# A change to a kernel

A Trainium2 kernel in raw Bass. Each change is traced through the code before it is run; then its result is given, and at the end why.

## The inputs

The reference program's inputs, by name, type and shape:

~~~text
x: float32 [2, 1024, 256]
ctx_1024: float32 [2, 77, 256]
mask_Bx1xSxS2_bk1: bool [2, 1, 1024, 77]
mask_Bx1xSxS2_ik1: int32 [2, 1, 1024, 77]
mask_BxSxS2_ik1: int32 [2, 1024, 77]
mask_BxS2_bf1: bool [2, 77]
L0_xattn_Wq: float32 [256, 256]
L0_xattn_bq: float32 [256]
L0_xattn_Wk: float32 [256, 256]
L0_xattn_bk: float32 [256]
L0_xattn_Wv: float32 [256, 256]
L0_xattn_bv: float32 [256]
L0_xattn_Wo: float32 [256, 256]
L0_xattn_bo: float32 [256]
L0_ffn_gate_w: float32 [8, 256]
L0_ffn_gate_b: float32 [8]
L0_ffn_expert_w: float32 [8, 256, 256]
L0_ffn_expert_b: float32 [8, 256]
L1_xattn_wq: float32 [256, 256]
L1_xattn_wk: float32 [256, 256]
L1_xattn_wv: float32 [256, 256]
L1_xattn_wo: float32 [256, 256]
L1_xattn_bo: float32 [256]
L1_ffn_rhs: float32 [256, 256]
L2_xattn_gamma: float32 [256]
L2_xattn_beta: float32 [256]
L2_ffn_gate_weight: float32 [8, 256]
L2_ffn_e_score_correction_bias: float32 [8]
L2_ffn_gate_proj: float32 [8, 128, 256]
L2_ffn_up_proj: float32 [8, 128, 256]
L2_ffn_down_proj: float32 [8, 256, 128]
L3_xattn_Wq: float32 [256, 1024]
L3_xattn_Wk: float32 [256, 256]
L3_xattn_Wv: float32 [256, 256]
L3_xattn_Wo: float32 [1024, 256]
L3_xattn_rel_pos_bias: float32 [16, 768]
L3_ffn_router_w: float32 [256, 8]
L3_ffn_router_b: float32 [8]
L3_ffn_w1: float32 [8, 256, 1024]
L3_ffn_b1: float32 [8, 1024]
L3_ffn_w2: float32 [8, 1024, 256]
L3_ffn_b2: float32 [8, 256]
L3_ffn_ow1: float32 [256, 1024]
L3_ffn_ob1: float32 [1024]
L3_ffn_ow2: float32 [1024, 256]
L3_ffn_ob2: float32 [256]
~~~

## The kernel

This version passes the check below. Parts that the changes do not touch are left out, as marked.

~~~python
from contextlib import ExitStack
import numpy as np
import concourse.bass as bass
from concourse import mybir
P = 128
ALU = mybir.AluOpType
ACT = mybir.ActivationFunctionType
F32 = mybir.dt.float32
BF16 = mybir.dt.bfloat16
I32 = mybir.dt.int32
U32 = mybir.dt.uint32
U8 = mybir.dt.uint8
AX = mybir.AxisListType.X
ds = bass.ds
B, S, D = 2, 1024, 256
T = B * S
NT = T // P
XW = 260
# ... lines 19 to 21 left out
RW = 32
HALF = NT // 2
PAD = 4
KC = D // P
SK = 77
H = 16
HD = D // H
HPB = 6
ROWS = 32
# ... lines 31 to 33 left out
POS_HEAD = [half * 8 + HPR * r + j for r in range(GROUPS) for half in range(KC) for j in range(HPR)]
NEG = -float(2 ** 100)
EPS = 1e-5
NBLK = -(-H * SK // P)
VHEADS = 2 * HPR
VHEAD0 = [min(j * P // SK // HPR * HPR, H - VHEADS) for j in range(NBLK)]
VPART = 4
# ... lines 41 to 45 left out
def is_static(i):
    return isinstance(i, int)
def inside(i):
    return not is_static(i) or 0 <= i < NT
def wait(eng, sem, value):
    if not is_static(value) or value > 0:
        eng.wait_ge(sem, value)
def pipeline(eng, step, first, lo, hi, last, turn=2):
# ... lines 54 to 60 left out
class Chain:
    def __init__(self, eng, sem, per_turn=0):
        self.eng, self.sem, self.base, self.n = eng, sem, 0, 0
    def at(self, base):
        self.base, self.n = base, 0
    def __call__(self, ins):
        self.n += 1
        ins.then_inc(self.sem, 1)
        self.eng.wait_ge(self.sem, self.base + self.n)
# ... lines 70 to 73 left out
def sem(c, name):
    c.stage_sems.append(c.nc.alloc_semaphore(name=name))
    return c.stage_sems[-1]
def keep_warm(c, bank, n):
    for _ in range(n):
        c.nc.tensor.matmul(bank[:, :], c.identb[:, :], c.RQ[:, :, :].rearrange("p k n -> p (k n)"), start=True, stop=True)
# ... lines 80 to 132 left out
    nv = c.nc.vector
# ... lines 134 to 138 left out
    chain(nv.scalar_tensor_tensor(out=c.ve[:, :], in0=c.ve[:, :], scalar=0.25, in1=c.ve[:, :],
                                  op0=ALU.mult, op1=ALU.mult))
    chain(nv.scalar_tensor_tensor(out=c.ve[:, :], in0=c.rstd[:, :], scalar=1.0 / D, in1=c.ve[:, :],
                                  op0=ALU.mult, op1=ALU.add))
# ... lines 143 to 150 left out
def load_stage(c, d):
    nc = c.nc
    x_in = [sem(c, f"x_in{b}") for b in range(B)]
    (const_in, ident_in, R_in, ctx_in, chain_s, identb_ok, rq_ok, rT_ps, rsB_ps, cx_ok,
     cx_ps, zero_ok) = [sem(c, n) for n in ("const_in", "ident_in", "R_in", "ctx_in", "load_chain", "identb_ok", "rq_ok",
# ... lines 156 to 252 left out
def sp_attn16_inputs(c, sp, d, w):
    for k, name in enumerate(("Wk", "Wv", "Wq", "Wo")):
# ... lines 255 to 266 left out
def attn16(c, n, has_bias, scale, n_in):
    nc = c.nc
    L = f"a{n}_"
    KT = sb(c, L + "KT", [P, KC, B * SK])
    KB = sb(c, L + "KB", [P, KC, B, HPR, SK])
    VB = sb(c, L + "VB", [P, B, NBLK, VHEADS * HD])
    V = sb(c, L + "V", [SK, B, D])
    rden = [sb(c, L + f"rden{b}", [P, H]) for b in range(2)]
    vsel, maskT = c.vsel, c.maskT
    names = ("k_ps", "k_sb", "kb_ok", "v_ps", "v_sb", "vb_ps", "v_raw", "ve_ok", "std_ok", "rstd_ok", "chain",
             "ln_ok", "lnT_ps", "lnT_ok", "q_ps", "qT_ok", "s_ps", "mx_ok", "shiftA", "shiftB", "exp_ok", "den_ok", "rd_ok",
             "norm_ok", "pT_ps", "pT_ok", "pv_ps", "oT_ok", "y_ps", "y_used", "biased")
    (k_ps, k_sb, kb_ok, v_ps, v_sb, vb_ps, v_raw, ve_ok, std_ok, rstd_ok, chain_s,
     ln_ok, lnT_ps, lnT_ok, q_ps, qT_ok, s_ps, mx_ok, shiftA, shiftB, exp_ok, den_ok, rd_ok,
     norm_ok, pT_ps, pT_ok, pv_ps, oT_ok, y_ps, y_used, biased) = [sem(c, L + s) for s in names]
# ... lines 282 to 294 stand in the diff
            if n == 1:
                for b in range(2):
                    sp.wait_ge(c.masked_out[b], 16 * (NT // 2))
        @block.gpsimd
        def _(pool):
            pool.wait_ge(rstd_ok, 1)
            def layer_norm(i, b):
                wait(pool, lnT_ps, i - 1)
                nc.gpsimd.tensor_scalar(c.ln[b][:, :], xt(c, i), mean_of(c, i), rstd_of(c, i),
                                        ALU.subtract, ALU.mult).then_inc(ln_ok, 1)
            def output_bias(i):
                pool.wait_ge(ln_ok, i + 1)
                nc.gpsimd.tensor_tensor(xt(c, i), xt(c, i), c.bo[:, :], ALU.add).then_inc(biased, 1)
            def normalise(i, b):
                pool.wait_ge(rd_ok, i + 1)
                nc.gpsimd.tensor_tensor(heads(c.prob[b]), heads(c.prob[b]),
                                        rden[b][:, :].unsqueeze(2).to_broadcast([P, H, SK]),
                                        ALU.mult).then_inc(norm_ok, 1)
            layer_norm(0, 0)
            layer_norm(1, 1)
            layer_norm(2, 0)
# ... lines 316 to 322 stand in the diff
                    output_bias(t + 3)
        @block.vector
        def _(dve):
            chain = Chain(dve, chain_s)
            nv = nc.vector
            dve_variance(c, chain, ve_ok)
            dve.wait_ge(std_ok, 1)
            nv.reciprocal(c.rstd[:, :], c.std[:, :]).then_inc(rstd_ok, 1)
# ... lines 331 to 333 left out
            if has_bias:
                nv.tensor_tensor(V[:, :, :], src, c.bv[0:SK, :].unsqueeze(1).to_broadcast([SK, B, D]),
# ... lines 336 to 339 left out
            for k in range(KC):
                for b in range(B):
                    last = nv.tensor_tensor(KB[:, k, b, :, :],
                                            KT[:, k, b * SK:(b + 1) * SK].unsqueeze(1).to_broadcast([P, HPR, SK]),
                                            c.hmask[:, :].unsqueeze(2).to_broadcast([P, HPR, SK]), ALU.mult)
            last.then_inc(kb_ok, 1)
            for q in range(3):
                dve.wait_ge(vb_ps, q + 1)
                j0, j1 = q * VPART, min((q + 1) * VPART, NBLK)
                src = bank_vb[q][:, 0:(j1 - j0) * B * VHEADS * HD].rearrange("p (j b g e) -> p j b g e", b=B, g=VHEADS, e=HD)
                sel = vsel[:, j0 * VHEADS:j1 * VHEADS].rearrange("p (j g) -> p j g", g=VHEADS)
                for b in range(B):
                    last = nv.tensor_tensor(VB[:, b, j0:j1, :].rearrange("p j (g e) -> p j g e", e=HD), src[:, :, b],
                                            sel.unsqueeze(3).to_broadcast([P, j1 - j0, VHEADS, HD]), ALU.mult)
                last.then_inc(v_sb, 1)
            def step(t, b):
                if inside(t):
                    dve.wait_ge(s_ps, t + 1)
                    nv.reduce_max(c.mx[:, :].rearrange("p (r h) -> p r h", r=GROUPS),
                                  sview.rearrange("p r (h k) -> p r h k", k=SK), AX).then_inc(mx_ok, 1)
                    wait(dve, pT_ps, (t - 1) * PG)
                    dve.wait_ge(mx_ok, t + 1)
                    for u, done in ((0, shiftA), (1, shiftB)):
                        r = slice(2 * u, 2 * u + 2)
                        nv.tensor_tensor(c.prob[b].rearrange("p (r h k) -> p r h k", r=GROUPS, k=SK)[:, r],
                                         sview[:, r].rearrange("p r (h k) -> p r h k", k=SK),
                                         c.mx[:, :].rearrange("p (r h) -> p r h", r=GROUPS)[:, r].unsqueeze(3)
                                         .to_broadcast([P, 2, HPB4, SK]), ALU.subtract).then_inc(done, 1)
                if inside(t - 2):
                    dve.wait_ge(y_ps, t - 1)
                    dve.wait_ge(biased, t - 1)
# ... lines 371 to 377 stand in the diff
                    wait(dve, norm_ok, t - 1)
                    nv.reciprocal(rden[b][:, :], c.den[:, :]).then_inc(rd_ok, 1)
            pipeline(dve, step, 0, 4, NT - 2, NT + 2)
        @block.scalar
        def _(act):
# ... lines 383 to 385 left out
            for k in range(KC):
                if has_bias:
                    ins = na.activation(KT[:, k, :], bank_k[k][:, 0:B * SK], ACT.Identity, bias=c.bk[:, k:k + 1])
                else:
                    ins = na.activation(KT[:, k, :], bank_k[k][:, 0:B * SK], ACT.Copy)
                ins.then_inc(k_sb, 1)
            def lnT_copy(i, b):
                act.wait_ge(lnT_ps, i + 1)
                wait(act, q_ps, i - 1)
                na.activation(c.lnT[b][:, :], bank_t[:, 0:D], ACT.Copy).then_inc(lnT_ok, 1)
            def q_copy(i, b):
# ... lines 397 to 401 left out
                                            ACT.Identity, bias=c.bq[:, k:k + 1])
                else:
                    ins = na.activation(c.qT[b][:, :], bank_t[:, 0:D], ACT.Copy)
                ins.then_inc(qT_ok, 1)
# ... lines 406 to 412 stand in the diff
                    cols = slice(u * (H // 2) * SK, (u + 1) * (H // 2) * SK)
                    na.activation(c.prob[b][:, cols], c.prob[b][:, cols], ACT.Exp, scale=scale).then_inc(exp_ok, 1)
            def pT_copy(i, b):
# ... lines 416 to 422 stand in the diff
            lnT_copy(1, 1)
            def step(t, b):
                if inside(t - 2):
                    oT_copy(t - 2, b)
                if inside(t + 1):
                    q_copy(t + 1, 1 - b)
                if inside(t):
                    exps(t, b)
                if inside(t - 1):
                    pT_copy(t - 1, 1 - b)
                if inside(t + 2):
# ... lines 434 to 436 left out
        def _(pe):
# ... lines 438 to 470 left out
            def scores(i, b, q0):
# ... lines 472 to 477 left out
                for half in range(KC):
                    for r in range(GROUPS):
                        rows = slice(r * ROWS, (r + 1) * ROWS)
                        last = nt.matmul(sview[:, r, half * half_cols:(half + 1) * half_cols],
                                         c.qT[b][rows, half * P:(half + 1) * P],
                                         KB[rows, half, b, :, :].rearrange("p h k -> p (h k)"),
                                         start=False, stop=(half == KC - 1), skip_group_check=True)
                last.then_inc(s_ps, 1)
# ... lines 486 to 498 stand in the diff
                pe.wait_ge(pT_ok, i * PG + PG)
                for j, pair in PV_ORDER:
# ... lines 501 to 511 stand in the diff
                last.then_inc(y_ps, 1)
            lnT(0, 0)
            queries(0, 0)
            value_blocks()
            lnT(1, 1)
            pe.wait_ge(kb_ok, 1)
            def step(t, b):
                if inside(t):
                    q0 = b * S + (t // 2) * P if is_static(t) else t * (P // 2) + (b * S - b * (P // 2))
                    scores(t, b, q0)
                if inside(t - 2):
# ... lines 523 to 533 stand in the diff
            pipeline(pe, step, 0, 4, NT - 2, NT + 2)
def sems(c, prefix, *names):
    return {n: sem(c, prefix + n) for n in names}
NORM = ("router_in", "lgT_ps", "lgT_ok", "ve_ok", "std_ok", "chain", "ln_ok", "lnT_ps", "lnT_ok")
def dve_ln_all(c, dve, s, chain):
    dve_rstd(c, dve, chain, s["ve_ok"], s["std_ok"])
    nv = c.nc.vector
    rows = c.ln + c.qT
    for i in range(NT):
        wait(dve, s["lnT_ps"], i - 3)
        nv.tensor_scalar(rows[i % 4][:, :], xt(c, i), mean_of(c, i), rstd_of(c, i),
                         ALU.subtract, ALU.mult).then_inc(s["ln_ok"], 1)
T_BANKS = (4, 6, 7)
BACK_BANKS = (5, 6)
def pe_ln_all(c, pe, s, w, router_in):
    nt = c.nc.tensor
    rows = c.ln + c.qT
# ... lines 551 to 579 left out
def act_ln_all(c, act, s):
    act_std(c, act, s["ve_ok"], s["std_ok"])
    na = c.nc.scalar
    def logits_copy(u):
        act.wait_ge(s["lgT_ps"], u + 1)
        na.activation(c.prob_pair[0][:, u * 2 * P:(u + 1) * 2 * P], c.ps[u][:, 0:2 * P], ACT.Copy).then_inc(s["lgT_ok"], 1)
    for i in range(NT):
        act.wait_ge(s["lnT_ps"], i + 1)
        na.activation(lnT_tile(c, i), c.ps[T_BANKS[i % 3]][:, 0:D].rearrange("p (k n) -> p k n", k=KC),
                      ACT.Copy).then_inc(s["lnT_ok"], 1)
# ... lines 590 to 597 left out
    nv = c.nc.vector
# ... lines 599 to 605 left out
    nv = c.nc.vector
    m2 = c.m2[:, :]
    top1(c, chain, l, g, keep, tmp, m)
    chain(nv.scalar_tensor_tensor(out=l2, in0=keep, scalar=NEG, in1=l, op0=ALU.mult, op1=ALU.add))
# ... lines 610 to 613 left out
def moe0(c, d):
# ... lines 615 to 620 left out
    s = sems(c, "m0_", *NORM, "mask2_in", "w_in", "logits_ps", "max_ok", "exp_ok", "gates_ok", "gT_ps", "gT_ok", "tile_in",
# ... lines 622 to 625 left out
    rel_in = [sem(c, f"m0_rel_in{j}") for j in range(2)]
    masked_out = c.masked_out
    row_in, row_ok, masked_ok = sem(c, "m0_row_in"), sem(c, "m0_row_ok"), sem(c, "m0_masked_ok")
    gates = g8(c.gates)
    mraw2 = c.prob_pair[1][0:SK, 0:B * S].bitcast(I32)
    with nc.Block() as block:
        @block.sync
        def _(sp):
# ... lines 634 to 644 left out
            sp.dma_start(c.xd[:, :].rearrange("(p r) n -> p r n", p=P),
                         c.hole3[:, :].unsqueeze(1).to_broadcast([P, (E3 * CAP + OVX * P) // P, XW])).then_inc(c.holes, 16)
            part = XROWS // P // 8
            for j in range(8):
                sp.dma_start(c.xd2[j * part * P:(j + 1) * part * P, :].rearrange("(p r) n -> p r n", r=part),
                             c.hole[:, :].unsqueeze(1).to_broadcast([P, part, XW])).then_inc(c.holes, 16)
        @block.vector
        def _(dve):
# ... lines 653 to 662 left out
            nv.tensor_tensor(l, l, bc(c.m1[:, :], 8), ALU.subtract).then_inc(s["max_ok"], 1)
            dve.wait_ge(s["exp_ok"], 1)
# ... lines 665 to 668 left out
            def step(i, b):
# ... lines 670 to 684 left out
                nv.tensor_tensor(c.acc[0][:, :], c.ps[4][:, 0:D], c.acc[0][:, :], ALU.add).then_inc(s["y_used"], 1)
                dve.wait_ge(s["y_used"], i + 1)
# ... lines 687 to 701 left out
        def _(act):
            na = nc.scalar
            act_ln_all(c, act, s)
            def step(i, b):
                wait(act, s["bias_ps"], i - 1)
                na.activation(c.lnT[b][:, :].rearrange("p (k n) -> p k n", k=KC), lnT_tile(c, i),
                              ACT.Copy).then_inc(s["tile_in"], 1)
# ... lines 709 to 711 left out
            na.activation(c.lg[:, :], c.lg[:, :], ACT.Exp).then_inc(s["exp_ok"], 1)
            for q in range(4):
                act.wait_ge(s["gT_ps"], q + 1)
                na.activation(gT[:, q * 512:(q + 1) * 512], c.ps[4 + q][0:8, :], ACT.Copy).then_inc(s["gT_ok"], 1)
# ... lines 716 to 746 left out
        def _(pe):
# ... lines 748 to 758 left out
            def bias(i, b):
                pe.wait_ge(s["gT_ok"], i // 4 + 1)
                wait(pe, s["y_used"], i)
# ... lines 762 to 779 left out
WM_ORDER = (1, 2, 3, 0)
# ... lines 781 to 786 left out
HB, DH, G = 16, 64, 4
# ... lines 788 to 802 left out
OVX = OVB + 2
# ... lines 804 to 816 left out
ROUTED = [(0, HALF), (HALF, NT // 4), (HALF + NT // 4, NT // 4)]
# ... lines 818 to 832 left out
        self.before = c.acc[0][:, 2 * n:2 * n + m]
# ... lines 834 to 837 left out
def first_expert(c, dve, r, u, logits, chain, read, nth=1):
    nv = c.nc.vector
# ... lines 840 to 844 left out
    nv.tensor_tensor(lg.rearrange("p (g t e) -> p g t e", t=2, e=8),
                     logits.rearrange("p (t g e) -> p g t e", t=2, e=RW)[:, 0:n // 2, :, 0:8],
                     r.rb.unsqueeze(1).unsqueeze(1).to_broadcast([P, n // 2, 2, 8]), ALU.add).then_inc(read, 1)
# ... lines 848 to 855 left out
    nv = c.nc.vector
# ... lines 857 to 864 left out
    nv = c.nc.vector
# ... lines 866 to 870 left out
    before, rank8, over8 = (t[:, 0:n * 8] for t in (r.before, r.rank8, r.over8))
# ... lines 872 to 890 left out
    nt = c.nc.tensor
# ... lines 892 to 898 left out
def pe_logits_back(c, r, u, bank):
    rows = ROUTED[u][1] // 2 * RW
    for t in range(2):
        last = c.nc.tensor.transpose(bank[:, t * P:t * P + rows], r.lgT[u % 2][0:rows, t * P:(t + 1) * P], c.ident[0:rows, 0:rows])
    return last
def logits_copy(c, r, u, bank):
    rows = ROUTED[u][1] // 2 * RW
    return c.nc.scalar.activation(r.lgT[u % 2][0:rows, :], bank[0:rows, 0:2 * P], ACT.Copy)
def pe_ranks(c, r, u, bank):
    n, _, cols = group_of(u)
# ... lines 909 to 920 left out
def middle(c, d):
# ... lines 922 to 977 left out
    bank_rT, bank_y8, bank_pT = c.ps[0], c.ps[1], c.ps[5][0:SK, 0:2 * P]
# ... lines 979 to 1065 left out
    def _(dve):
        nv = nc.vector
# ... lines 1068 to 1320 left out
        chain(nv.scalar_tensor_tensor(out=gone[:, :], in0=owner[:, :], scalar=float(NT), in1=gone[:, :],
                                      op0=ALU.mult, op1=ALU.subtract))
# ... lines 1323 to 1325 left out
        for k in range(4):
            dve.wait_ge(s["wm_ps"], k + 1)
            for o in range(KC):
                cols = slice(WM_ORDER[k] * 512, (WM_ORDER[k] + 1) * 512)
# ... lines 1330 to 1383 left out
    def _(act):
        na = nc.scalar
# ... lines 1386 to 1406 left out
        def exps(p):
            act.wait_ge(s["nb_ok"], p + 1)
            wait(act, s["pT_ps"], p - 1)
            for i in (2 * p, 2 * p + 1):
                na.activation(c.prob[p % 2][:, i % 2 * SK:i % 2 * SK + SK], bank_s[p % 2][:, i % 2 * SK:i % 2 * SK + SK],
                              ACT.Exp, bias=nb[:, i:i + 1], scale=rstd["A"][:, i:i + 1],
                              accum_out=rsum[:, i:i + 1]).then_inc(s["exp_ok"], 1)
        def pT_copy(p):
            if p == 0:
                act.wait_ge(s["pz_ok"], 2)
            act.wait_ge(s["pT_ps"], p + 1)
            wait(act, s["pv_ps"], p - 1)
            na.activation(pTs[p % 2][0:SK, :], bank_pT, ACT.Copy).then_inc(s["pT_ok"], 1)
        def pv_copy(p):
            act.wait_ge(s["pv_ps"], p + 1)
            na.activation(c.lnk[:, 2 * p * D:2 * p * D + 2 * D], bank_vg, ACT.Copy).then_inc(s["pv_ok"], 1)
        def logits_copy(u):
            act.wait_ge(s["lg_ps"], u + 1)
            na.activation(lgT[u][:, :], bank_lg, ACT.Copy).then_inc(s["lgT_ok"], 1)
# ... lines 1426 to 1494 left out
        def bT_copy(b):
            act.wait_ge(s["bT_ps"], b + 1)
            wait(act, s["gu_ps"], b - 1)
            na.activation(xT[b % 2][:, :], c.ps[2 + b % 2][:, 0:D], ACT.Copy).then_inc(s["bT_ok"], 1)
# ... lines 1499 to 1503 left out
        def hT_copy(b):
            act.wait_ge(s["hT_ps"], b + 1)
            wait(act, s["y_ps"], b - 1)
            na.activation(hT[b % 2][:, :], c.ps[4 + b % 2][:, 0:P], ACT.Copy).then_inc(s["hT_ok"], 1)
# ... lines 1508 to 1534 left out
    def _(pe):
        nt = nc.tensor
# ... lines 1537 to 1569 left out
        def scores(p):
            pe.wait_ge(s["xT_ok"], 2 * p + 2)
            wait(pe, s["exp_ok"], 2 * p - 2)
# ... lines 1573 to 1580 left out
        def prob_transpose(p):
            pe.wait_ge(s["exp_ok"], 2 * p + 2)
            wait(pe, s["pT_ok"], p)
            if p == 0:
                pe.wait_ge(s["rw_set"], KC)
            for b in range(B):
                last = nt.transpose(bank_pT[:, b * P:(b + 1) * P], c.prob[p % 2][:, b * SK:(b + 1) * SK], c.ident[:, :])
            last.then_inc(s["pT_ps"], 1)
        def weighted_values(p):
            pe.wait_ge(s["pT_ok"], p + 1)
# ... lines 1591 to 1596 left out
            last.then_inc(s["pv_ps"], 1)
# ... lines 1598 to 1711 left out
        for n in range(8):
            b, m = n // 4, n % 4
            for o in range(2):
                rows = slice(o * DH, (o + 1) * DH)
                wait(pe, s["vw_ok"], 2 * n + o - 2)
                nt.matmul(bank_vw[(2 * n + o) % 3][0:SK, :], VT[rows, m, b * SK:(b + 1) * SK],
                          Wo3[rows, 2 * m:2 * m + 2, :].rearrange("p a n -> p (a n)"), start=True, stop=True).then_inc(s["vw_ps"], 1)
# ... lines 1719 to 1729 left out
        def transpose(b):
            k = b % RING
            pe.wait_ge(x_in[k], 16 * (b // RING + 1))
            wait(pe, s["bT_ok"], b - 1)
            for h in range(KC):
                last = nt.transpose(c.ps[2 + b % 2][:, h * P:(h + 1) * P], xb[:, k, h * P:(h + 1) * P], c.ident[:, :])
            last.then_inc(s["bT_ps"], 1)
# ... lines 1737 to 1743 left out
        def down(b, col):
            pe.wait_ge(s["hT_ok"], b + 1)
            wait(pe, s["y_ok"], b - 1)
            nt.matmul(c.ps[6 + b % 2][:, 0:D], hT[b % 2][:, :], WD[:, ds(col, D)], start=True, stop=True).then_inc(s["y_ps"], 1)
# ... lines 1748 to 1752 left out
        cols = {t: load_col(t) for t in range(2)}
        transpose(0)
        transpose(1)
        for t in range(NB2 + 2):
            if t < NB2:
                if t >= 2:
                    cols[t] = load_col(t)
                gate_up(t, cols[t])
            if t + 2 < NB2:
                transpose(t + 2)
            if t >= 2:
                down(t - 2, cols[t - 2])
            if 1 <= t <= NB2:
                hid_transpose(t - 1)
# ... lines 1767 to 1773 stand in the diff
    Wq, C, Sn, KB, VW = c.gWq, c.gC, c.gSn, c.gKB, c.gVW
    bias = [sb(c, f"g_bias{j}", [P, HB * SK]) for j in range(2)]
    t1, t2, qr = (sb(c, "g_" + n, [P, HB * DH]) for n in ("t1", "t2", "qr"))
    qT = [sb(c, f"g_qT{b}", [P, HB * DH]) for b in range(2)]
    rden = [sb(c, f"g_rden{b}", [P, HB]) for b in range(2)]
    s = sems(c, "g_", *NORM, "q_ps", "roped", "rope_ok", "qT_ps", "qT_ok", "s_ps",
             "vw0_in", "s_used", "shifted", "exp_ok", "rd_ok", "p_ok", "pT_ps", "pT_ok", "y_ps", "x_ok", "bias0_in", "bias1_in", "links",
             "vw1_in", "r_in", "r_ve_ok", "r_std_ok", "r_ln_ok", "r_lnT_ps", "r_lnT_ok", "r_lg_ps", "r_lgT_ok", "r_back_ps",
             "r_up_ok", "r_lg_read", "r_oh_ok", "r_pre_ps", "r_pre_read", "r_slot_ok")
    bias_in, vw_in = [s["bias0_in"], s["bias1_in"]], [s["vw0_in"], s["vw1_in"]]
    r, spare = Router(c), sb(c, "g_spare", [P, 1])
    tile = lambda t: TOKEN_ORDER[t]
    sview = c.psall[:, 0:3 * 512].rearrange("p (b n) -> p b n", b=3)
    qview = c.psall[:, 3 * 512:5 * 512].rearrange("p (h e) -> p h e", e=DH)
    ring = [c.ps[5], c.ps[6]]
# ... lines 1789 to 1794 stand in the diff
        def load_bias(t):
            sp.dma_start(bias[t % 2][:, :], c.mb_dram[tile(t) * P:(tile(t) + 1) * P, :]).then_inc(bias_in[t % 2], 16)
        def load_vw(b):
            sp.dma_start(VW[:, b, 0:NB - 1, :], c.vw_dram[b, 0:(NB - 1) * P, :].rearrange("(j p) n -> p j n", p=P)
                         ).then_inc(vw_in[b], 16)
            sp.dma_start(VW[0:LASTB, b, NB - 1, :], c.vw_dram[b, (NB - 1) * P:HB * SK, :]).then_inc(vw_in[b], 16)
# ... lines 1801 to 1814 left out
    def _(pool):
        ng = nc.gpsimd
        def step(t, q):
# ... lines 1818 to 1823 left out
            if t == NT - 2:
                pool.wait_ge(s["r_slot_ok"], 1)
                for k in range(3):
                    scatter_tile(c, r, k)
            if inside(t) and t < NT - 1:
                pool.wait_ge(s["rd_ok"], t + 1)
                ng.tensor_tensor(heads(c.prob[b]), heads(c.prob[b]),
                                 rden[b][:, :].unsqueeze(2).to_broadcast([P, HB, SK]), ALU.mult).then_inc(s["p_ok"], 1)
# ... lines 1832 to 1837 left out
    def _(dve):
        nv = nc.vector
        chain = Chain(dve, s["chain"])
        rows = [expert_rows(c, o) for o in range(2)]
# ... lines 1842 to 1852 left out
        def variance(v, done):
# ... lines 1854 to 1862 left out
            nv.tensor_scalar(c.ve[:, v], c.ve[:, v], EPS, None, ALU.add).then_inc(done, 1)
# ... lines 1864 to 1870 left out
        def layer_norm(i, b):
            wait(dve, s["lnT_ps"], i - 1)
            nv.tensor_scalar(c.ln[b][:, :], xt(c, tile(i)), mean_of(c, i), rstd_of(c, i),
                             ALU.subtract, ALU.mult).then_inc(s["ln_ok"], 1)
# ... lines 1875 to 1879 left out
        def rope(i, b):
# ... lines 1881 to 1886 left out
            bch = lambda ap: ap.unsqueeze(1).to_broadcast([P, HB, ap.shape[-1]])
# ... lines 1888 to 1894 left out
        links = Chain(dve, s["links"])
        def shift(t, q):
            b = q % 2
            p = heads(c.prob[b])
            dve.wait_ge(s["s_ps"], t + 1)
            dve.wait_ge(bias_in[b], 16 * (t // 2 + 1))
            wait(dve, s["pT_ps"], t * 3 - 3)
            n = HPB * SK
            nv.tensor_tensor(c.prob[b][:, 0:2 * n].rearrange("p (q n) -> p q n", q=2), sview[:, 0:2, 0:n],
                             bias[b][:, 0:2 * n].rearrange("p (q n) -> p q n", q=2), ALU.add)
            nv.tensor_tensor(c.prob[b][:, 2 * n:HB * SK], sview[:, 2, 0:4 * SK], bias[b][:, 2 * n:HB * SK],
# ... lines 1906 to 1925 stand in the diff
                u = (t - HALF) // 4
                _, ones8, _ = group_of(u)
                dve.wait_ge(s["r_std_ok"], u + 1)
                chain(nv.reciprocal(c.rstd[:, ones8], c.std[:, ones8]))
                for k in range(ones8.start, ones8.stop):
                    nv.tensor_scalar(c.lnk[:, k * D:(k + 1) * D], xt(c, tile(k)), mean_of(c, k), rstd_of(c, k),
                                     ALU.subtract, ALU.mult).then_inc(s["r_ln_ok"], 1)
            if t == HALF + 2:
# ... lines 1934 to 1940 left out
                nv.tensor_copy(r.onesb, c.ones[:, :]).then_inc(s["r_up_ok"], 1)
            if t == HALF + 6:
                row_statistics(c, 1)
            if t == HALF + 7:
                dve.wait_ge(s["r_back_ps"], 2)
                first_expert(c, dve, r, 1, c.ps[4][:, 0:2 * P], chain, s["r_lg_read"], 2).then_inc(s["r_oh_ok"], 1)
        def places(t):
            if t == LOGITS_AT:
                dve.wait_ge(s["r_back_ps"], 1)
                first_expert(c, dve, r, 0, c.ps[1][:, 0:2 * P], chain, s["r_lg_read"]).then_inc(s["r_oh_ok"], 1)
                first_slot(c, r, 0, chain)
            if t == RANKS_AT:
                dve.wait_ge(s["r_pre_ps"], 1)
                slots(c, dve, r, 0, c.ps[0], chain, s["r_pre_read"]).then_inc(s["r_slot_ok"], 1)
            if t == HALF + 7:
                first_slot(c, r, 1, chain)
                dve.wait_ge(s["r_pre_ps"], 2)
                slots(c, dve, r, 1, c.ps[0], chain, s["r_pre_read"], 2).then_inc(s["r_slot_ok"], 1)
        def step(t, q):
# ... lines 1960 to 1981 left out
            if t % 4 == 0 and inside(t + 7):
                variance(slice(*TILE_GROUPS[GROUP_OF[t + 7]]), s["ve_ok"])
# ... lines 1984 to 1989 left out
    def _(act):
        na = nc.scalar
        def deviation(k):
            v = slice(*TILE_GROUPS[k])
# ... lines 1994 to 1996 left out
        def lnT_copy(i, b):
            act.wait_ge(s["lnT_ps"], i + 1)
            wait(act, s["q_ps"], i - 1)
            na.activation(c.lnT[b][:, :], ring[1][:, 0:D], ACT.Copy).then_inc(s["lnT_ok"], 1)
        def qT_copy(i, b):
            wait(act, s["s_ps"], i - 1)
            for u in range(2):
# ... lines 2004 to 2011 stand in the diff
                act.wait_ge(s["pT_ps"], i * 3 + (u + 1))
                if u < 2:
                    ins = na.activation(c.pT[b][:, u * 512:(u + 1) * 512], ring[u][:, :], ACT.Copy)
                else:
                    na.activation(c.pT[b][:, 8 * P:9 * P], ring[0][:, 0:P], ACT.Copy)
                    ins = na.activation(c.pT[b][0:LASTB, 9 * P:10 * P], ring[0][0:LASTB, P:2 * P], ACT.Copy)
                ins.then_inc(s["pT_ok"], 1)
        def route(t):
            for k, bank in ROUTED_AT.get(t, ()):
                act.wait_ge(s["r_lnT_ps"], k + 1)
                na.activation(lnT_tile(c, k), c.ps[bank][:, 0:D].rearrange("p (k n) -> p k n", k=KC),
                              ACT.Copy).then_inc(s["r_lnT_ok"], 1)
# ... lines 2024 to 2026 left out
        def step(t, q):
# ... lines 2028 to 2031 left out
            if inside(t - 1):
# ... lines 2033 to 2053 left out
    def _(pe):
        nt = nc.tensor
        def lnT(i, b):
            pe.wait_ge(s["ln_ok"], i + 1)
            wait(pe, s["pT_ok"], i * 3 - 7)
# ... lines 2059 to 2069 left out
        def q_transpose(i, b):
            pe.wait_ge(s["rope_ok"], i + 1)
            for u in range(2):
                if u == 0:
                    wait(pe, s["pT_ok"], i * 3 - 3)
                else:
                    pe.wait_ge(s["lnT_ok"], min(i + 2, NT) if is_static(i) else i + 2)
# ... lines 2077 to 2080 left out
        def scores(t, b):
            pe.wait_ge(s["qT_ok"], t * 2 + 2)
            wait(pe, s["s_used"], t)
            for m in range(HB // 2):
                o = (m % 3) * 2 * SK
                last = nt.matmul(sview[:, m // 3, o:o + 2 * SK], qT[b][:, m * P:(m + 1) * P],
                          KB[:, t // HALF, m // 2, :, :].rearrange("p r k -> p (r k)"),
                          start=(m % 3 == 0), stop=(m % 3 == 2 or m == HB // 2 - 1), skip_group_check=True)
            last.then_inc(s["s_ps"], 1)
# ... lines 2090 to 2095 stand in the diff
                    pe.wait_ge(s["pT_ok"], i * 3 + 1)
                for j in range(4 * u, min(4 * u + 4, NB)):
                    w = P if j < NB - 1 else LASTB
                    last = nt.transpose(ring[u % 2][0:w, (j % 4) * P:(j % 4 + 1) * P],
# ... lines 2100 to 2108 stand in the diff
            last.then_inc(s["y_ps"], 1)
        def route(t):
            if t in ROUTED_AT or t in (LOGITS_AT, RANKS_AT):
                pe.wait_ge(s["s_used"], t + 1)
            for k, bank in ROUTED_AT.get(t, ()):
# ... lines 2114 to 2118 left out
            if t == LOGITS_AT:
                pe.wait_ge(s["r_in"], 16 * 3)
                pe.wait_ge(s["r_lnT_ok"], HALF)
                pe_logits(c, r, 0, c.ps[0]).then_inc(s["r_lg_ps"], 1)
            if t == RANKS_AT:
                pe.wait_ge(s["r_up_ok"], 1)
                pe.wait_ge(s["r_oh_ok"], 1)
                pe_ranks(c, r, 0, c.ps[0]).then_inc(s["r_pre_ps"], 1)
        def back(t):
            if t == LOGITS_AT:
# ... lines 2129 to 2135 stand in the diff
            if t - 1 == RANKS_AT:
                pe.wait_ge(s["r_pre_read"], 1)
        def step(t, q):
            b = q % 2
            banks_read(t)
# ... lines 2141 to 2146 stand in the diff
                pe.wait_ge(s["s_used"], NT)
                pe_ranks(c, r, 1, c.ps[0]).then_inc(s["r_pre_ps"], 1)
            if inside(t - 1):
# ... lines 2150 to 2156 stand in the diff
                pe_logits_back(c, r, 1, c.ps[4]).then_inc(s["r_back_ps"], 1)
            if inside(t + 2):
                lnT(t + 2, b)
            if inside(t - 1):
                output(t - 1, 1 - b)
            if inside(t + 1):
                q_transpose(t + 1, 1 - b)
            route(t)
            if inside(t + 2):
# ... lines 2166 to 2172 stand in the diff
            step(t, t % 4)
        keep_warm(c, c.ps[3], 6)
    return programs
def moe3(c, d):
    nc = c.nc
    rt, LAST = Router(c), ROUTED[2][0]
# ... lines 2179 to 2185 left out
    X = [sb(c, f"x_X{u}", [P, 2, XW]) for u in range(4)]
# ... lines 2187 to 2192 left out
    XLo, xTo, yo, ido, yto = c.oT[0], c.oT[1], c.qT[0], sb(c, "x_ido", [P, 1], U32), c.ln[0]
# ... lines 2194 to 2213 left out
    with nc.Block() as block:
        @block.sync
        def _(sp):
# ... lines 2217 to 2249 left out
            for e in range(E3):
# ... lines 2251 to 2253 left out
                if e % 2 == 1 and e + 2 < E3:
                    sp.wait_ge(s["y_ps"], third(e // 2) + 1)
# ... lines 2256 to 2296 left out
        def _(dve):
# ... lines 2298 to 2300 left out
            for k in range(LAST, NT):
                nv.tensor_scalar(c.lnk[:, k * D:(k + 1) * D], xt(c, TOKEN_ORDER[k]), mean_of(c, k), rstd_of(c, k),
                                 ALU.subtract, ALU.mult).then_inc(s["ln_ok"], 1)
# ... lines 2304 to 2339 left out
            def finish(ch, parts, rows):
                dve.wait_ge(s["y_ps"], ch + 1)
# ... lines 2342 to 2348 left out
                nv.tensor_tensor(y[:, :], y[:, :], rows, ALU.add).then_inc(s["y_ok"], 1)
            def over_rows(n):
                return Xo[:, ds(n * XW, D)]
            def over_normal(n):
                wait(dve, s["oT_ps"], n)
                nv.tensor_scalar(XLo[:, :], over_rows(n), Xo[:, ds(n * XW + MEAN, 1)], Xo[:, ds(n * XW + RSTD, 1)],
                                 ALU.subtract, ALU.mult).then_inc(s["oxl_ok"], 1)
            def over_copy(n):
                dve.wait_ge(s["oT_ps"], n + 1)
                nv.tensor_copy(xTo[:, :], c.ps[0][:, 0:D]).then_inc(s["oT_ok"], 1)
# ... lines 2359 to 2389 left out
        def _(act):
            na = nc.scalar
            act_std(c, act, s["ve_ok"], s["std_ok"])
            for n, k in enumerate(range(LAST, NT)):
                act.wait_ge(s["lnT_ps"], n + 1)
                na.activation(lnT_tile(c, k), c.ps[T3[n % 3]][:, 0:D].rearrange("p (k n) -> p k n", k=KC),
                              ACT.Copy).then_inc(s["lnT_ok"], 1)
# ... lines 2397 to 2399 left out
            for e in range(E3):
                if e >= 2:
                    wait(act, s["y_ps"], third(e // 2 - 1) + 1)
# ... lines 2403 to 2421 left out
        def _(pe):
# ... lines 2423 to 2456 left out
            def outputs(e):
                b = e % 2
                pe.wait_ge(w2_in[b], 16 * (e // 2 + 1))
                for r in range(2):
# ... lines 2461 to 2467 left out
                    last.then_inc(s["y_ps"], 1)
            def third_outputs(p):
# ... lines 2470 to 2475 left out
                last.then_inc(s["y_ps"], 1)
# ... lines 2477 to 2494 left out
            def over_step(n):
                pe.wait_ge(s["oT_ok"], n + 1)
# ... lines 2497 to 2517 left out
def build(nc, d):
    c = Core()
    with ExitStack() as ctx:
# ... lines 2521 to 2547 left out
        c.oT, c.pT = pair("oT", [P, D]), pair("pT", [P, NBLK * P])
        c.prob_pair = [sb(c, f"prob{b}", [P, MH * CAP]) for b in range(2)]
        c.prob = [t[:, 0:H * SK] for t in c.prob_pair]
        rows = (E3 * CAP + OVX * P, XW)
# ... lines 2552 to 2563 left out
        c.mx = sb(c, "mx", [P, H])
        c.den = sb(c, "den", [P, H])
# ... lines 2566 to 2577 left out
        c.ps = [c.psall[:, k * 512:(k + 1) * 512] for k in range(8)]
# ... lines 2579 to 2590 left out
def host_arrays(inputs):
# ... lines 2592 to 2598 left out
    cols = (np.array(POS_HEAD)[:, None] * HD + np.arange(HD)).reshape(-1)
# ... lines 2600 to 2633 left out
    rows = np.concatenate([a["mask_BxS2_bf1"].reshape(-1), np.zeros(160 - B * SK, a["mask_BxS2_bf1"].dtype)])
# ... lines 2635 to 2667 left out
~~~

## The check

Each version is built for the chip and then run in the instruction-level simulator with its race detector on. The run must end, and the outputs must be finite and agree with the reference within bounds. A version can fail by a data race, a semaphore race, a deadlock, NaN or inf, wrong values, a read of memory that it has not written, or a refusal by the build. The simulator fills memory that was never written with NaN and refuses most reads of bytes that still belong to an earlier tile.

## Change 1, to the kernel above

~~~diff
--- before.py
+++ after.py
@@ -282,13 +282,16 @@
     w_in = c.w_in
     sview = c.psall[:, 0:GROUPS * 512].rearrange("p (r n) -> p r n", r=GROUPS)[:, :, 0:HPB4 * SK]
     bank_k = [c.ps[2], c.ps[3]]
-    bank_pT = [c.ps[4], c.ps[5], c.ps[6]]
-    bank_o = bank_y = c.ps[6]
+    final = lambda i: is_static(i) and i == NT - 1
+    bank_pT = lambda i: [c.ps[4], c.ps[5], c.ps[7] if final(i) else c.ps[6]]
+    bank_o = lambda i: c.ps[2] if final(i) else c.ps[6]
+    bank_y = c.ps[6]
     bank_t = c.ps[7]
     bank_v = c.ps[4]
     bank_vb = [c.ps[4], c.ps[5], c.ps[6]]
     half_cols = HPR * SK
     heads = lambda ap: ap.rearrange("p (h k) -> p h k", k=SK)
+    side = lambda u: slice(u * (H // 2), (u + 1) * (H // 2))
     with nc.Block() as block:
         @block.sync
         def _(sp):
@@ -316,7 +319,7 @@
             pool.wait_ge(w_in, 16 * n_in)
             for i in range(3):
                 output_bias(i)
-            for t in range(NT):
+            for t in range(NT - 1):
                 normalise(t, t % 2)
                 if inside(t + 4 - 1):
                     layer_norm(t + 3, (t + 3) % 2)
@@ -371,7 +374,19 @@
                     nv.tensor_tensor(xt(c, t - 2), xt(c, t - 2), bank_y[:, 0:D], ALU.add).then_inc(y_used, 1)
                     dve.wait_ge(y_used, t - 1)
                     nv.bn_stats(bst_of(c, t - 2), xt(c, t - 2))
-                if inside(t):
+                if final(t):
+                    for u in range(2):
+                        dve.wait_ge(exp_ok, t * 2 + u + 1)
+                        done = nv.reduce_sum(c.den[:, side(u)], heads(c.prob[b])[:, side(u)], AX)
+                    done.then_inc(den_ok, 1)
+                    dve.wait_ge(den_ok, t + 1)
+                    nv.reciprocal(rden[b][:, :], c.den[:, :]).then_inc(rd_ok, 1)
+                    dve.wait_ge(rd_ok, t + 1)
+                    for u in range(2):
+                        nv.tensor_tensor(heads(c.prob[b])[:, side(u)], heads(c.prob[b])[:, side(u)],
+                                         rden[b][:, side(u)].unsqueeze(2).to_broadcast([P, H // 2, SK]),
+                                         ALU.mult).then_inc(norm_ok, 1)
+                elif inside(t):
                     dve.wait_ge(exp_ok, t * 2 + 2)
                     nv.reduce_sum(c.den[:, :], heads(c.prob[b]), AX).then_inc(den_ok, 1)
                     dve.wait_ge(den_ok, t + 1)
@@ -406,7 +421,7 @@
             def oT_copy(i, b):
                 act.wait_ge(pv_ps, i + 1)
                 wait(act, y_ps, i - 1)
-                na.activation(c.oT[b][:, :], bank_o[:, 0:D], ACT.Copy).then_inc(oT_ok, 1)
+                na.activation(c.oT[b][:, :], bank_o(i)[:, 0:D], ACT.Copy).then_inc(oT_ok, 1)
             def exps(i, b):
                 for u, ready in ((0, shiftA), (1, shiftB)):
                     act.wait_ge(ready, i + 1)
@@ -416,7 +431,7 @@
                 wait(act, pv_ps, i - 1)
                 for g, (j0, j1) in enumerate(PGROUPS):
                     act.wait_ge(pT_ps, i * PG + (g + 1))
-                    na.activation(c.pT[b][:, j0 * P:j1 * P], bank_pT[g][:, 0:(j1 - j0) * P],
+                    na.activation(c.pT[b][:, j0 * P:j1 * P], bank_pT(i)[g][:, 0:(j1 - j0) * P],
                                   ACT.Copy).then_inc(pT_ok, 1)
             lnT_copy(0, 0)
             q_copy(0, 0)
@@ -486,13 +501,15 @@
             def prob_transpose(i, b):
                 pe.wait_ge(norm_ok, i + 1)
                 for g, (j0, j1) in enumerate(PGROUPS):
+                    if final(i) and g == 1:
+                        pe.wait_ge(norm_ok, NT + 1)
                     if g < 2:
                         wait(pe, pT_ok, i * PG + (g - 2))
-                    else:
+                    elif not final(i):
                         wait(pe, y_used, i)
                     for j in range(j0, j1):
                         rows = min(P, H * SK - j * P)
-                        last = nt.transpose(bank_pT[g][0:rows, (j - j0) * P:(j - j0 + 1) * P],
+                        last = nt.transpose(bank_pT(i)[g][0:rows, (j - j0) * P:(j - j0 + 1) * P],
                                             c.prob[b][:, j * P:j * P + rows], c.ident[:, :])
                     last.then_inc(pT_ps, 1)
             def weighted_values(i, b):
@@ -501,11 +518,13 @@
                     m, g, rows = pair // GROUPS, pair % GROUPS, min(P, H * SK - j * P)
                     v0 = (pair * HPR - VHEAD0[j]) * HD
                     blocks = [jj for jj, pp in PV_ORDER if pp == pair]
-                    last = nt.matmul(bank_o[g * ROWS:(g + 1) * ROWS, m * P:(m + 1) * P], VB[0:rows, b, j, v0:v0 + ROWS],
+                    last = nt.matmul(bank_o(i)[g * ROWS:(g + 1) * ROWS, m * P:(m + 1) * P], VB[0:rows, b, j, v0:v0 + ROWS],
                                      c.pT[b][0:rows, j * P:(j + 1) * P], start=(j == blocks[0]), stop=(j == blocks[-1]))
                 last.then_inc(pv_ps, 1)
             def project(i, b):
                 pe.wait_ge(oT_ok, i + 1)
+                if final(i):
+                    pe.wait_ge(y_used, i)
                 for k in range(KC):
                     last = nt.matmul(bank_y[:, 0:D], c.oT[b][:, k * P:(k + 1) * P], c.W[3][:, k, :],
                                      start=(k == 0), stop=(k == KC - 1))
@@ -523,11 +542,13 @@
                     weighted_values(t - 2, b)
                 if inside(t + 1):
                     queries(t + 1, 1 - b)
+                if final(t - 1):
+                    prob_transpose(t - 1, 1 - b)
                 if inside(t - 2):
                     project(t - 2, b)
                 if inside(t + 2):
                     lnT(t + 2, b)
-                if inside(t - 1):
+                if inside(t - 1) and not final(t - 1):
                     if is_static(t) and t == 1:
                         pe.wait_ge(v_sb, 3)
                     prob_transpose(t - 1, 1 - b)
@@ -1767,7 +1788,7 @@
         keep_warm(c, c.ps[0], 44)
     return programs
 ROUTED_AT = {HALF + 1: ((0, 0), (1, 1), (2, 2)), HALF + 2: ((3, 0), (4, 1), (5, 2)), HALF + 3: ((6, 0), (7, 1)),
-             HALF + 5: ((8, 1), (9, 2)), HALF + 6: ((10, 0), (11, 1))}
+             HALF + 5: ((8, 1), (9, 2)), HALF + 6: ((10, 3), (11, 4))}
 LOGITS_AT, RANKS_AT = HALF + 4, HALF + 5
 def attn_gqa(c, d):
     nc = c.nc
@@ -1789,6 +1810,7 @@
     bank_y = c.ps[7]
     heads = lambda t: t[:, 0:HB * SK].rearrange("p (h k) -> p h k", k=SK)
     jof = lambda i, b, n: i % HALF * n
+    sides = lambda t: [slice(0, HB)] if t < NT - 1 else [slice(0, HB // 2), slice(HB // 2, HB)]
     programs = Programs()
     @programs.sync
     def _(sp):
@@ -1906,20 +1928,24 @@
                              ALU.add).then_inc(s["s_used"], 1)
             dve.wait_ge(s["s_used"], t + 1)
             links(nv.reduce_max(c.mx[:, :], p, AX))
-            nv.tensor_tensor(p, p, c.mx[:, :].unsqueeze(2).to_broadcast([P, HB, SK]),
-                             ALU.subtract).then_inc(s["shifted"], 1)
+            for h in sides(t):
+                nv.tensor_tensor(p[:, h], p[:, h], c.mx[:, h].unsqueeze(2).to_broadcast([P, h.stop - h.start, SK]),
+                                 ALU.subtract).then_inc(s["shifted"], 1)
         def residual(i, b):
             dve.wait_ge(s["y_ps"], i + 1)
             nv.tensor_tensor(xt(c, tile(i)), xt(c, tile(i)), bank_y[:, 0:D], ALU.add).then_inc(s["x_ok"], 1)
         def sums(t, b):
-            dve.wait_ge(s["exp_ok"], t + 1)
+            p = heads(c.prob[b])
             wait(dve, s["p_ok"], t - 1)
-            links(nv.reduce_sum(c.den[:, :], heads(c.prob[b]), AX))
+            for u, h in enumerate(sides(t)):
+                dve.wait_ge(s["exp_ok"], t + u + 1)
+                links(nv.reduce_sum(c.den[:, h], p[:, h], AX))
             nv.reciprocal(rden[b][:, :], c.den[:, :]).then_inc(s["rd_ok"], 1)
             if t == NT - 1:
                 dve.wait_ge(s["rd_ok"], t + 1)
-                nv.tensor_tensor(heads(c.prob[b]), heads(c.prob[b]), rden[b][:, :].unsqueeze(2).to_broadcast([P, HB, SK]),
-                                 ALU.mult).then_inc(s["p_ok"], 1)
+                for h in sides(t):
+                    nv.tensor_tensor(p[:, h], p[:, h], rden[b][:, h].unsqueeze(2).to_broadcast([P, h.stop - h.start, SK]),
+                                     ALU.mult).then_inc(s["p_ok"], 1)
         layer_norm(1, 1)
         def route(t):
             if t in (HALF + 1, HALF + 5):
@@ -2004,8 +2030,10 @@
                 act.wait_ge(s["qT_ps"], i * 2 + (u + 1))
                 na.activation(qT[b][:, u * 512:(u + 1) * 512], ring[u][:, :], ACT.Copy).then_inc(s["qT_ok"], 1)
         def exps(t, b):
-            act.wait_ge(s["shifted"], t + 1)
-            na.activation(c.prob[b][:, :], c.prob[b][:, :], ACT.Exp).then_inc(s["exp_ok"], 1)
+            for u, h in enumerate(sides(t)):
+                cols = slice(h.start * SK, h.stop * SK)
+                act.wait_ge(s["shifted"], t + u + 1)
+                na.activation(c.prob[b][:, cols], c.prob[b][:, cols], ACT.Exp).then_inc(s["exp_ok"], 1)
         def pT_copy(i, b):
             wait(act, s["y_ps"], i - 1)
             for u in range(3):
@@ -2090,6 +2118,8 @@
         def prob_transpose(i, b):
             pe.wait_ge(s["p_ok"], i + 1)
             for u in range(3):
+                if i == NT - 1 and u == 1:
+                    pe.wait_ge(s["p_ok"], NT + 1)
                 if u < 2:
                     pe.wait_ge(s["qT_ok"], min(i * 2 + 3 + u, 2 * NT) if is_static(i) else i * 2 + (3 + u))
                 else:
@@ -2100,9 +2130,10 @@
                                         c.prob[b][:, j * P:j * P + w], c.ident[:, :])
                 last.then_inc(s["pT_ps"], 1)
         def output(i, b):
-            pe.wait_ge(s["pT_ok"], i * 3 + 3)
             wait(pe, s["x_ok"], i)
             for j in range(NB):
+                if j == 0 or (j % 4 == 0 and i == NT - 1):
+                    pe.wait_ge(s["pT_ok"], i * 3 + (j // 4 + 1 if i == NT - 1 else 3))
                 w = P if j < NB - 1 else LASTB
                 last = nt.matmul(bank_y[:, 0:D], c.pT[b][0:w, j * P:(j + 1) * P], VW[0:w, i // HALF, j, :],
                                  start=(j == 0), stop=(j == NB - 1))
@@ -2129,7 +2160,7 @@
                 pe.wait_ge(s["r_lgT_ok"], 1)
                 pe_logits_back(c, r, 0, c.ps[1]).then_inc(s["r_back_ps"], 1)
         def banks_read(t):
-            if t - 1 in ROUTED_AT:
+            if t - 1 in ROUTED_AT and ROUTED_AT[t - 1][-1][1] < 3:
                 pe.wait_ge(s["r_lnT_ok"], ROUTED_AT[t - 1][-1][0] + 1)
             if t - 1 == LOGITS_AT:
                 pe.wait_ge(s["r_lg_read"], 1)
@@ -2141,6 +2172,7 @@
             if inside(t):
                 scores(t, b)
             if t == HALF + 7:
+                pe.wait_ge(s["r_lnT_ok"], ROUTED[2][0])
                 pe_logits(c, r, 1, c.ps[3]).then_inc(s["r_lg_ps"], 1)
             if t == NT:
                 pe.wait_ge(s["r_oh_ok"], 2)
@@ -2150,7 +2182,7 @@
                 if t - 1 in (0, HALF):
                     pe.wait_ge(vw_in[t // HALF], 16 * 2)
                 if t == NT:
-                    keep_warm(c, c.ps[3], 8)
+                    keep_warm(c, c.ps[3], 2)
                 prob_transpose(t - 1, 1 - b)
             if t == HALF + 7:
                 pe.wait_ge(s["r_lgT_ok"], 2)
@@ -2166,7 +2198,7 @@
                 queries(t + 2, b)
             back(t)
             if t == NT - 2:
-                keep_warm(c, c.ps[3], 10)
+                keep_warm(c, c.ps[0], 10)
         step(-2, 2)
         keep_warm(c, c.ps[0], 12)
         for t in range(-1, NT + 1):
~~~

### Trace

1. Hunks in order (NT=16, HALF=8, H=16, SK=77, so half the heads span 616 columns).
- attn16 banks: tile 15 takes ps[7] for pT group 2 and ps[2] for `bank_o`; adds `final`, `side`.
- Pool loop ends at t=14: one `norm_ok` increment fewer.
- DVE final branch: split sums, reciprocal, two multiplies, each incrementing `norm_ok`.
- `oT_copy`, `pT_copy`: banks per tile.
- `prob_transpose`: `norm_ok` ≥ 17 at g=1; no `y_used` wait for tile 15.
- `weighted_values` bank; `project(15)` waits `y_used` ≥ 15.
- PE step 16: transposes of tile 15 move ahead of `project(14)`.
- `ROUTED_AT[14]`: banks 3, 4 replace 0, 1.
- `sides`; gqa `shift`, `sums`, `exps` split tile 15 (`shifted`, `exp_ok`, `p_ok` reach 17).
- gqa `prob_transpose` waits `p_ok` ≥ 17; `output` staggers `pT_ok`.
- `banks_read` skips t=15; `r_lnT_ok` ≥ 12 precedes `pe_logits`.
- `keep_warm`: count 2 on ps[3]; the t=14 call moves to ps[0].

2. Does `final` fire? The body of `pipeline` is left out. Its arguments `0, 4, NT - 2, NT + 2` and the existing `is_static` tests point to static steps from 14 on. `PG` and `PGROUPS` are left out too; three pT banks give PG=3.

3. attn16 totals. Pool raises `norm_ok` 15 times, DVE twice: 17, the largest value waited for. `exp_ok` waits are 31 and 32, and ACT gives two per tile. `den_ok` and `rd_ok` reach 16. Pool's dropped trip t=15 held only `normalise(15)` and its `rd_ok` wait, since `inside(18)` is false. Every wait is reachable.

4. The final branch omits `wait(dve, norm_ok, t - 1)`. Can the reciprocal overwrite `rden[1]` while Pool's `normalise(13)` reads it? DVE step 15 has `wait(dve, pT_ps, (t - 1) * PG)` = 42 ahead of the reciprocal, the transposes of tile 13, and those followed `pe.wait_ge(norm_ok, 14)`. At that point only Pool has incremented, so this chain protects `rden[1]`.

5. `norm_ok` now has two producers. Is Pool's 15th increment, `normalise(14)`, ordered before DVE's two? Pool starts it after `rd_ok` ≥ 15, at the end of DVE step 14. The waits DVE passes in step 15 before the multiplies:
- `s_ps` ≥ 16: `scores(15)`, first in PE step 15.
- `pT_ps` ≥ 42: tile 13, implies `norm_ok` ≥ 14 only.
- `y_ps` ≥ 14: `project(13)`, issued in PE step 15 ahead of `prob_transpose(14)`.
- `biased` ≥ 14: `output_bias(13)`, Pool trip t=10.
- `exp_ok` ≥ 31, 32: `exps(15)`. ACT step 15 runs `oT_copy(13)`, `exps(15)`, then `pT_copy(14)`. The copy that depends on `normalise(14)` comes after the exps.
- `mx_ok`, `y_used`, `den_ok`, `rd_ok`: DVE's own.
DVE step 14 waited only `norm_ok` ≥ 13. None of these descends from `normalise(14)`.

6. Consequence for PE. `prob_transpose(14)` has `pe.wait_ge(norm_ok, i + 1)` = 15. It is met by 15 Pool increments, or by 14 Pool plus DVE's first. The wait for 16 in `prob_transpose(15)` is likewise met by 15+1 or by 14+2. In the second ordering PE transposes `prob[0]` while Pool still scales it. Pool's single multiply will probably finish before DVE's long step 15, so the values would be right. The increments themselves are unordered, which makes these waits ones that different increments can meet. The passing version had Pool as the only producer, so the ambiguity is new.

7. ps[7] for pT group 2 of tile 15. It is `bank_t`; its last readers are `lnT_copy(15)` and `q_copy(15)` on ACT, by step 14. `exps(15)` follows in ACT step 15, and PE's wait on `norm_ok` ≥ 17 includes DVE increments that depend on those exps. Blocks 8 and 9 fill columns 0:256, block 9 only 80 rows. The copy reads all 128 rows, and the rest hold earlier `bank_t[:, 0:D]` data, written and finite.

8. Groups 0 and 1 at step 16 wait `pT_ok` ≥ 43 and 44, the copies of tile 14 out of ps[4] and ps[5]. With four blocks per bank, group 0 reads columns 0:512, inside side 0's 616. Group 1 crosses 616 and has the wait for 17.

9. ps[2] as `bank_o(15)`. It held scores of tile 15, read by DVE's shifts. `weighted_values(15)` waits `pT_ok` ≥ 48, downstream of those shifts through exp, normalise and transpose. Each pair opens with `start=(j == blocks[0])`. ps[6]: `weighted_values(14)` follows the `y_used` ≥ 14 wait in `prob_transpose(14)`. `project(15)` waits `oT_ok` ≥ 16 and `y_used` ≥ 15, so tile 14's y has been read before it is overwritten.

10. gqa routed banks 3, 4 at t=14 are `qview`. `queries(15)` wrote them in step 13 and `rope(15)` reads them. In step 14 `q_transpose(15)` waits `rope_ok` ≥ 16 before `route(14)`; the placement of that increment is left out. `queries(16)` is outside the range. At t=15, `ROUTED[2][0]` = 12 covers the ACT copies k=10, 11 before `pe_logits` writes ps[3] and `pe_logits_back` writes ps[4]. `scores(15)` touches banks 0 to 2 only, so the skipped `banks_read` wait guards nothing there. At t=14 the last bank of `ROUTED_AT[13]` is 2, below 3, and the wait for 10 stays.

11. `keep_warm` on ps[0] at t=14. DVE's `shift(14)` reads that bank. `route(14)` has `pe.wait_ge(s["s_used"], t + 1)` = 15 because 14 is in `ROUTED_AT`. The rank read of ps[0] was awaited by `r_pre_read` ≥ 1 in `banks_read(14)`. `scores(15)` then opens bank 0 with `start=True`, and the Trainium skill, TensorE: Matmul & The Clock Gate, states that matmuls start and finish in program order. The wait on `s_used` makes this write safe.

12. gqa counts for tile 15: `shifted` 16, 17; `exp_ok` 16, 17; `p_ok` 15 from Pool plus 2. `links` counts its own calls, so the extra sum is absorbed. u=0 reads columns 0:512 of 616. `output(15)` waits `pT_ok` 46, 47, 48 at j = 0, 4, 8, matching the copies of blocks 0-3, 4-7, 8-9. `p_ok` already had two producers. The DVE step order that relates them is left out; a printed candidate is `r_back_ps` ≥ 2, raised after `prob_transpose(14)`. No comparable link exists in the attn16 DVE step of step 5.

13. Operands: the new DVE instructions are SBUF fp32 on all 128 partitions, and no tensor is added.

14. Weighing. The bank moves close on printed waits, and no count hangs. One fault stands: in attn16, Pool's `normalise(14)` and DVE's final multiplies increment `norm_ok` with no order between them, under PE's waits for 15 and 16. It is structural and lies in the first attention stage. The derived data race on `prob[0]` ranks second, as it needs the unlikely schedule. The forecast is a semaphore race on `norm_ok`, with a pass possible if the detector accepts the order it observes.

Verdict before the run: it fails with a semaphore race (chance of passing: 24 in 100).

### Result

The version failed with a semaphore race.

~~~text
SemaphoreRace: DVE (I-487) increments semaphore 148:a0_norm_ok from 15 to 16 and is not ordered after PE (I-1183)'s wait for it >= 15, which can be met by Pool (I-282) (incremented it to 15) and also by this update: on hardware the wait may pass after either.
~~~

## Trying a fix

Steps 5 and 6 found it: DVE's first final multiply raises a0_norm_ok from 15 to 16, unordered with PE's wait for 15, which Pool's normalise(14) should meet. DVE has to wait for Pool's fifteenth increment before the multiplies; a wait there leaves sums and reciprocal early.

~~~diff
--- before.py
+++ after.py
@@ -383,4 +383,5 @@
                     nv.reciprocal(rden[b][:, :], c.den[:, :]).then_inc(rd_ok, 1)
                     dve.wait_ge(rd_ok, t + 1)
+                    dve.wait_ge(norm_ok, t)
                     for u in range(2):
                         nv.tensor_tensor(heads(c.prob[b])[:, side(u)], heads(c.prob[b])[:, side(u)],
~~~

At t = 15 the wait is for 15, which only Pool can supply, so both DVE increments follow the increments that PE's wait for 15 counts. Their own order on DVE serves the waits for 16 and 17. No cycle arises: normalise(14) needs `rd_ok` 15, given in DVE step 14. The main risk is a second fault hidden behind this one, likely in the bank moves or in gqa's `p_ok`, whose ordering lines are partly left out. Chance of passing: 82 in 100.

The patched version passed the check.

The pass confirms that `dve.wait_ge(norm_ok, t)` orders DVE's two increments after Pool's fifteenth; the patched version was not run on a chip. It cures the fault. It gives up the overlap of DVE's final multiplies with Pool's `normalise(14)`, while the split sums and the reciprocal keep theirs. The forecast's worry over gqa's `p_ok`, partly a guess at left-out lines, did not come true. No hunk was tested alone.

## Why change 1 failed

The deciding rule is the one behind the message: an increment able to meet a wait must be one that it counts, or be ordered after the wait or after the increments that it counts. In the passing kernel Pool alone incremented `norm_ok`, so its own order protected each count.

A chip is exposed too. The Trainium skill, Trainium Architecture — The Big Picture, states that engines synchronise only through semaphores, so a late Pool would let PE transpose `prob[0]` before it is scaled (not run).

The trace in hindsight. Steps 5 and 6 decided it and hold. The result settles step 14's doubt, since the detector objects although Pool reached 15 first, and the `a0_` prefix fits its placing in the first attention stage. It also confirms step 2's inference about the left-out `pipeline`, as DVE's final branch ran. Steps 7 and 8 assumed the unprinted `PGROUPS`; steps 10 and 12 rested on left-out lines. The patched version passed with those hunks and gqa's two producers of `p_ok` unchanged, so the check found no fault there. The race on `prob[0]` that step 14 ranked second is closed by the same wait, since only Pool can now meet the wait for 15.

To carry over. When the last trip of a pipelined stage moves to another engine and keeps the same counting semaphore, list every wait on it, the previous tile's included, and check whether the new engine's increments can fill that count before the old engine's last one. If such an increment is ordered neither after the wait nor after the increments that the wait counts, the count no longer names which work is done.
